# A change to a kernel

A Trainium2 kernel in raw Bass. Each change is traced through the code before it is run; then its result is given, and at the end why.

## The inputs

From the reference program:

~~~python
kernel_name = 'mk_adj_resnorm_d1_adj_r2_bd391c'
_drawn_inputs = setup_inputs
def setup_inputs(seed: int=0):
    np.random.seed(seed)
    _w = jnp.asarray
    def _rec_inputs():
        import jax
        import jax.numpy as jnp
        _gk = jax.random.key(seed)
        x = -0.0004039 + 1 * jax.random.normal(jax.random.fold_in(_gk, 1), (64, 128, 384), jnp.float32)
        _w = (1.0 + jnp.arange(128, dtype=jnp.float32)) ** (-0.5)
        _w = _w / _w.mean()
        _pij = jnp.clip(0.125 * _w[:, None] * _w[None, :], 0.0, 1.0)
        _a = jax.random.uniform(jax.random.fold_in(_gk, 2), (64, 128, 128)) < _pij
        _af = _a.astype(jnp.float32)
        adj = _af
        return (x, adj)
    x, adj = _rec_inputs()
    def _L0_gnn_setup():
        import jax, jax.numpy as jnp
        import numpy as np
        B, S, H, L = (32, 256, 384, 2)
        def _layer_norm(z, a, b, eps=0.001):
            mu = jnp.mean(z, axis=-1, keepdims=True)
            sigma = jnp.std(z, axis=-1, keepdims=True, ddof=1)
            return (z - mu) / (sigma + eps) * a + b
        key = jax.random.key(seed)
        ks = jax.random.split(key, 6)
        hidden_state = jax.random.normal(ks[0], (B, S, H), dtype=jnp.float32)
        adjacency_matrix = (jax.random.uniform(ks[1], (B, S, S)) < 0.2).astype(jnp.float32)
        W_left = 0.05 * jax.random.normal(ks[2], (L, H, H), dtype=jnp.float32)
        W_right = 0.05 * jax.random.normal(ks[3], (L, H, H), dtype=jnp.float32)
        W_lin = 0.05 * jax.random.normal(ks[4], (L, H, H), dtype=jnp.float32)
        b_lin = jnp.zeros((L, H), dtype=jnp.float32)
        ln_a = jnp.ones((L, H), dtype=jnp.float32)
        ln_b = jnp.zeros((L, H), dtype=jnp.float32)
        return {'hidden_state': hidden_state, 'adjacency_matrix': adjacency_matrix, 'W_left': W_left, 'W_right': W_right, 'W_lin': W_lin, 'b_lin': b_lin, 'ln_a': ln_a, 'ln_b': ln_b}
    _L0_gnn_all = _L0_gnn_setup()
    _L0_gnn_in = {k: v for k, v in _L0_gnn_all.items() if k in ('W_left', 'W_right', 'W_lin', 'b_lin', 'ln_a', 'ln_b')}
    del _L0_gnn_all
    return {'x': x, 'adj': adj, 'L0_gnn_W_left': _L0_gnn_in['W_left'], 'L0_gnn_W_right': _L0_gnn_in['W_right'], 'L0_gnn_W_lin': _L0_gnn_in['W_lin'], 'L0_gnn_b_lin': _L0_gnn_in['b_lin'], 'L0_gnn_ln_a': _L0_gnn_in['ln_a'], 'L0_gnn_ln_b': _L0_gnn_in['ln_b']}
def setup_inputs(seed=0):
    import zlib
    import numpy as np
    out = dict(_drawn_inputs(seed))
    spreads = {'L0_gnn_b_lin': (0.0, 0.1), 'L0_gnn_ln_a': (1.0, 0.2), 'L0_gnn_ln_b': (0.0, 0.1)}
    factors = {}
    for name, (base, spread) in spreads.items():
        noise = np.random.default_rng([zlib.crc32(name.encode()), seed]).standard_normal(out[name].shape)
        drawn = base * np.exp(spread * noise) if base else spread * noise
        out[name] = jnp.asarray(drawn.astype(out[name].dtype))
    for name, factor in factors.items():
        out[name] = (out[name] * factor).astype(out[name].dtype)
    return out
~~~

## The kernel

This version passes the check below. Parts that the changes do not touch are left out, as marked.

~~~python
from contextlib import ExitStack
from math import sqrt
import concourse.bass as bass
from concourse import mybir
ALU = mybir.AluOpType
ACT = mybir.ActivationFunctionType
F32 = mybir.dt.float32
F32R = mybir.dt.float32r
P = 128
def gnn_resnorm_kernel(nc, x, adj, w_left, w_right, w_lin, b_lin, ln_a, ln_b, out):
    B, S, H = x.shape
    L = w_left.shape[0]
    G = 4
    KC = H // P
    NO = 2 * KC
    PAIRS = B // G // 2
    HV = H + 2
    assert S == P and L == 2 and B % (2 * G) == 0
    SCALE = 1.0 / sqrt(H)
    BESSEL = sqrt(H / (H - 1))
    x_g = x.rearrange("(g q) s h -> g s q h", q=G)
    adj_g = adj.rearrange("(g q) s t -> g s q t", q=G)
    out_g = out.rearrange("(g q) s h -> g s q h", q=G)
    with ExitStack() as ctx:
        def sb(name, shape, dt=F32):
            return ctx.enter_context(nc.sbuf_tensor(name, shape, dt))
        def sem(name):
            return ctx.enter_context(nc.semaphore(name))
        w_hi = [[sb(f"w{d}{l}_hi", [P, KC, H], F32R) for d in "LR"] for l in range(L)]
        w_lo = [[sb(f"w{d}{l}_lo", [P, KC, H], F32R) for d in "LR"] for l in range(L)]
        wlin_hi = [sb(f"wlinT{l}_hi", [P, KC, H], F32R) for l in range(L)]
        wlin_lo = [sb(f"wlinT{l}_lo", [P, KC, H], F32R) for l in range(L)]
# ... lines 33 to 43 left out
        h_full = sb("h_full", [P, 2, G * P])
        adjT = [sb(f"adjT{s}", [P, G, P]) for s in range(2)]
        mask = [sb(f"mask{s}", [P, G, 2, P]) for s in range(2)]
        adj_in = [sb(f"adj_in{s}", [P, G, P]) for s in range(2)]
        x_in = [sb(f"x_in{s}", [P, G, H]) for s in range(2)]
        x_res = sb("x_res", [P, G, H])
        c_sb = [sb(f"c_sb{i}", [P, G, HV]) for i in range(2)]
        y_out = sb("y_out", [P, G, H])
        b_bc = sb("b_bc", [P, L, H])
        a1_bc = sb("a1_bc", [P, H])
        b1_bc = sb("b1_bc", [P, H])
# ... lines 55 to 57 left out
        side_of = sb("side_of", [P, 2, P])
        half = sb("half", [P, G])
        mhalf = sb("mhalf", [P, G])
# ... lines 61 to 69 left out
        fvar = sb("fvar", [P, G])
        rstd = sb("rstd", [P, G])
        def bank(name):
            return ctx.enter_context(nc.psum_tensor(name, [P, 512], F32))
        ps_v = [bank(f"ps_v{i}") for i in range(2)]
        ps_n = [bank(f"ps_n{i}") for i in range(2)]
        ps_u = [bank(f"ps_u{i}") for i in range(2)]
        ps_c = bank("ps_c")
        ps_t = bank("ps_t")
        d_x = [sem(f"d_x{s}") for s in range(2)]
        d_adj = [sem(f"d_adj{s}") for s in range(2)]
        d_xres = sem("d_xres")
        d_out = sem("d_out")
# ... lines 83 to 88 left out
        pe_w = sem("pe_w")
        act_whi = sem("act_whi")
        dve_wlo = sem("dve_wlo")
# ... lines 92 to 94 left out
        pe_n = sem("pe_n")
        pe_u = sem("pe_u")
        pe_c = sem("pe_c")
        act_h = sem("act_h")
        act_thi = sem("act_thi")
        act_at = sem("act_at")
        act_vhi = sem("act_vhi")
        act_nhi = sem("act_nhi")
        act_exp = sem("act_exp")
        act_ehi = sem("act_ehi")
        act_c = sem("act_c")
        act_norm = sem("act_norm")
        dve_tlo = sem("dve_tlo")
        dve_vb = sem("dve_vb")
        dve_nlo = sem("dve_nlo")
        dve_um = sem("dve_um")
# ... lines 111 to 120 left out
        dve_fvar = sem("dve_fvar")
# ... lines 122 to 126 left out
        pool_rstd = sem("pool_rstd")
        pool_za = sem("pool_za")
        pool_z = sem("pool_z")
        pool_mask = sem("pool_mask")
        def need(eng, s, n):
            if not isinstance(n, int) or n > 0:
                eng.wait_ge(s, n)
        def run(eng, step):
            step(-1, 3, False, True, False, False)
            for u in range(4):
                step(0, u, True, True, u > 0, False)
            with eng.Fori(1, PAIRS - 1) as pair:
                for u in range(4):
                    step(pair, u, True, True, True, u < 2)
            for u in range(4):
                step(PAIRS - 1, u, True, u < 3, True, u < 2)
            step(PAIRS, 0, False, False, True, True)
            step(PAIRS, 1, False, False, False, True)
        block = ctx.enter_context(nc.Block())
        @block.sync
        def _(sp):
# ... lines 148 to 150 left out
            def load_w(i):
                sp.dma_start(stage[i], w_src[i].rearrange("(c p) h -> p c h", p=P)).then_inc(d_w[i], 16)
# ... lines 153 to 171 left out
            def step(pair, u, this, after, before, before2):
                slot = u % 2
                if this and after and u == 0:
                    need(sp, pe_t, 3 * (4 * pair + 1))
                    sp.dma_start(x_in[0][:, :, :], x_g[2 * pair + 2]).then_inc(d_x[0], 16)
                    need(sp, pool_mask, 2 * (2 * pair + 1))
                    sp.dma_start(adj_in[0][:, :, :], adj_g[2 * pair + 2]).then_inc(d_adj[0], 16)
                pair_at = pair if isinstance(pair, int) else sp.snap(2 * pair)
                if before2:
                    need(sp, dve_y, 4 * (2 * (pair - 1) + slot + 1))
                if before2 and u == 0:
                    sp.dma_start(x_res[:, :, :], x_g[2 * pair - 1]).then_inc(d_xres, 16)
                if this and u == 1:
                    if isinstance(pair, int) and pair == 0:
                        sp.wait_ge(dve_wlo, 9)
                    sp.dma_start(x_res[:, :, :], x_g[2 * pair if isinstance(pair, int) else pair_at])\
                        .then_inc(d_xres, 16)
                if this and after and u == 0 or this and after and u == 1:
                    if u == 1:
                        need(sp, pe_t, 3 * (4 * pair + 2))
                        sp.dma_start(x_in[1][:, :, :], x_g[2 * pair + 3]).then_inc(d_x[1], 16)
                        need(sp, pool_mask, 2 * (2 * pair + 2))
                        sp.dma_start(adj_in[1][:, :, :], adj_g[2 * pair + 3]).then_inc(d_adj[1], 16)
                if before2:
                    need(sp, dve_out, 4 * (2 * (pair - 1) + slot + 1))
                    sp.dma_start(out_g[2 * (pair - 1) + slot], y_out[:, :, :]).then_inc(d_out, 16)
            def last_pair(pair, u, this, after, before, before2):
                if isinstance(pair, int) and pair == PAIRS - 1:
                    if u == 0:
                        step(pair, 0, False, False, before, before2)
                    elif u == 1:
                        sp.wait_ge(dve_y, 4 * (2 * (pair - 1) + 2))
                        sp.dma_start(x_res[:, :, :], x_g[2 * pair]).then_inc(d_xres, 16)
                        sp.wait_ge(dve_out, 4 * (2 * (pair - 1) + 2))
                        sp.dma_start(out_g[2 * (pair - 1) + 1], y_out[:, :, :]).then_inc(d_out, 16)
                else:
                    step(pair, u, this, after, before, before2)
# ... lines 209 to 211 left out
        def _(pe):
            def product3(dst, parts, first, last):
                s_hi, s_lo, m_hi, m_lo = parts
                nc.tensor.matmul(dst, s_hi, m_hi, start=first, stop=False)
                nc.tensor.matmul(dst, s_hi, m_lo, start=False, stop=False)
                return nc.tensor.matmul(dst, s_lo, m_hi, start=False, stop=last)
            def wlin_transposes(l, stage):
                pe.wait_ge(d_w[3 * l], 16)
                for c in range(KC):
                    if l > 0 or c > 0:
                        pe.wait_ge(dve_wlo, 5 * l + c)
                    for o in range(KC):
                        last = nc.tensor.transpose(ps_c[:, o * P:(o + 1) * P],
                                                   stage[:, o, c * P:(c + 1) * P], ident[:, :])
                    last.then_inc(pe_w, 1)
            def step(pair, u, this, after, before, before2):
                k = 4 * pair + u
# ... lines 229 to 231 left out
                def values(q):
                    if q == 0:
                        need(pe, dve_tlo, 3 * (k + 1))
                    need(pe, dve_vb, 4 * k + q - 1)
                    for c in range(KC):
                        last = product3(ps_v[q % 2][:, 0:H],
                                        (hT_hi[hb][:, c, q, :], hT_lo[hb][:, c, q, :],
                                         wlin_hi[layer][:, c, :], wlin_lo[layer][:, c, :]),
                                        c == 0, c == KC - 1)
                    last.then_inc(pe_v, 1)
                def projection(o):
                    ch, side = divmod(o, 2)
                    need(pe, dve_nlo, 6 * k + o - 1)
                    for c in range(KC):
                        last = product3(ps_n[o % 2][:, :],
                                        (w_hi[layer][side][:, c, ch * P:(ch + 1) * P],
                                         w_lo[layer][side][:, c, ch * P:(ch + 1) * P],
                                         hT_hi[hb][:, c, :, :], hT_lo[hb][:, c, :, :]),
                                        c == 0, c == KC - 1)
                    last.then_inc(pe_n, 1)
                def scores(q):
                    if q == 0:
                        need(pe, dve_nlo, 6 * (k + 1))
                    if q % 2 == 0:
                        need(pe, dve_um, 2 * (k - 1) + q // 2 + 1)
                    for c in range(KC):
                        last = product3(ps_u[q // 2][:, (q % 2) * 256:(q % 2) * 256 + 256],
                                        (hT_hi[hb][:, c, q, :], hT_lo[hb][:, c, q, :],
                                         n_hi[:, c, q, :, :], n_lo[:, c, q, :, :]),
                                        c == 0, c == KC - 1)
                    if q % 2:
                        last.then_inc(pe_u, 1)
                def context(q):
                    need(pe, pool_elo, 2 * (k - 1) + q // 2 + 1)
                    need(pe, pool_vlo, 4 * (k - 1) + q + 1)
                    need(pe, act_vhi, 4 * (k - 1) + q + 1)
                    need(pe, act_c, 4 * (k - 1) + q)
                    product3(ps_c[:, 0:HV], (e_hi[:, q, :], e_lo[:, q, :], v_hi[pb][:, q, :],
                                             v_lo[pb][:, q, :]), True, True).then_inc(pe_c, 1)
                def transposes(c):
                    if u in (0, 3):
                        tp = pair + (u == 3)
                        src = x_in[pb]
                        if c == 0:
                            need(pe, d_x[pb], 16 * (tp + 1))
                    else:
                        src = c_sb[pb]
                        if c == 0:
                            need(pe, act_norm, 4 * k)
                    if c:
                        if u in (0, 3):
                            need(pe, dve_tlo, 3 * (k + 1) + c)
                        else:
                            need(pe, act_h, 3 * (2 * pair + u - 1) + c)
                    elif u == 0:
                        need(pe, act_at, 2 * pair + 1)
                    elif u == 1:
                        need(pe, act_at, 2 * pair + 2)
                    elif u == 2:
                        need(pe, act_h, 3 * (2 * pair + 1))
                    else:
                        need(pe, act_h, 3 * (2 * pair + 2))
                    for q in range(G):
                        last = nc.tensor.transpose(ps_t[:, q * P:(q + 1) * P],
                                                   src[:, q, c * P:(c + 1) * P], ident[:, :])
                    last.then_inc(pe_t, 1)
                def adj_transposes():
                    if u in (0, 3):
                        tp = pair + (u == 3)
                        need(pe, d_adj[pb], 16 * (tp + 1))
                        need(pe, dve_tlo, 3 * (k + 2))
                        for q in range(G):
                            last = nc.tensor.transpose(ps_t[:, q * P:(q + 1) * P],
                                                       adj_in[pb][:, q, :], ident[:, :])
                        last.then_inc(pe_at, 1)
                if first_unit:
                    pe.wait_ge(dve_wlo, 5)
                if this:
                    values(0)
                    values(1)
                    values(2)
                if before:
                    context(0)
                if this:
                    values(3)
                if before:
                    context(1)
                if this:
                    projection(0)
                if before:
                    context(2)
                if this:
                    projection(1)
                if before:
                    context(3)
                if this:
                    for o in range(2, NO):
                        projection(o)
                if first_unit:
                    wlin_transposes(1, x_res)
                for q in range(G):
                    if after and q < KC:
                        transposes(q)
                    if after and q == KC:
                        adj_transposes()
                    if this:
                        scores(q)
            pe.wait_ge(ident_ready, 1)
            wlin_transposes(0, c_sb[0])
            run(pe, step)
        @block.scalar
        def _(act):
            def split_hi(piece_out, piece_in):
                nc.scalar.activation(piece_out, piece_in, ACT.Copy).then_inc(act_whi, 1)
            def wlin_hi_parts(l):
                for c in range(KC):
                    act.wait_ge(pe_w, KC * l + c + 1)
                    split_hi(wlin_hi[l][:, c, :], ps_c[:, 0:H])
            def w_hi_parts(l, stage):
                for side in range(2):
                    act.wait_ge(d_w[3 * l + 1 + side], 16)
                    split_hi(w_hi[l][side][:, :, :], stage[side])
            def step(pair, u, this, after, before, before2):
# ... lines 355 to 357 left out
                def exponent(p):
                    need(act, dve_us, 2 * (k - 1) + p + 1)
                    nc.scalar.activation(ex[:, p], ex[:, p], ACT.Exp, scale=SCALE).then_inc(act_exp, 1)
                def e_high(p):
                    need(act, pool_e, 2 * (k - 1) + p + 1)
                    need(act, pe_c, 4 * (k - 2) + 2 * p + 2)
                    nc.scalar.activation(e_hi[:, 2 * p:2 * p + 2, :], ex[:, p], ACT.Copy)\
                        .then_inc(act_ehi, 1)
                def v_high(q):
                    need(act, dve_vb, 4 * k + q + 1)
                    need(act, pe_c, 4 * (k - 2) + q + 1)
                    nc.scalar.activation(v_hi[hb][:, q, 0:H], vb[:, q % 2, :], ACT.Copy)\
                        .then_inc(act_vhi, 1)
                def c_copy(q):
                    need(act, pe_c, 4 * (k - 1) + q + 1)
                    if u in (0, 3):
                        pass
                    nc.scalar.activation(c_sb[pb][:, q, :], ps_c[:, 0:HV], ACT.Copy).then_inc(act_c, 1)
                def n_high(o):
                    ch, side = divmod(o, 2)
                    need(act, pe_n, 6 * k + o + 1)
                    need(act, pe_u, 2 * k)
                    nc.scalar.activation(n_hi[:, ch, :, side, :],
                                         ps_n[o % 2][:, :].rearrange("p (q i) -> p q i", q=G),
                                         ACT.Copy).then_inc(act_nhi, 1)
                def normalize(q):
                    if q == 0:
                        need(act, dve_shift, k)
                    nc.scalar.activation(c_sb[pb][:, q, 0:H], c_sb[pb][:, q, 0:H], ACT.Identity,
                                         bias=shift[:, q:q + 1], scale=gain[:, q:q + 1])\
                        .then_inc(act_norm, 1)
                def h_high(c):
                    need(act, pe_t, 3 * (k + 1) + c + 1)
                    hi = hT_hi[pb][:, c, :, :]
                    if u in (0, 3):
                        nc.scalar.activation(hi, ps_t[:, :].rearrange("p (q i) -> p q i", q=G), ACT.Copy)\
                            .then_inc(act_thi, 1)
                        return
                    n = 3 * (2 * pair + u - 1) + c + 1
                    need(act, dve_tlo, 3 * (k + 1) + c - 1)
                    nc.scalar.activation(h_full[:, c % 2, :], ps_t[:, :], ACT.Relu,
                                         bias=b0_col[:, c:c + 1], scale=a0_col[:, c:c + 1])\
                        .then_inc(act_h, 1)
                    need(act, act_h, n)
                    nc.scalar.activation(hi, h_full[:, c % 2, :].rearrange("p (q i) -> p q i", q=G),
                                         ACT.Copy).then_inc(act_thi, 1)
                def adj_copy():
                    if u in (0, 3):
                        tp = pair + (u == 3)
                        need(act, pe_at, 2 * tp + pb + 1)
                        need(act, pool_e, 2 * k)
                        nc.scalar.activation(adjT[pb][:, :, :],
                                             ps_t[:, :].rearrange("p (q i) -> p q i", q=G), ACT.Copy)\
                            .then_inc(act_at, 1)
                if before:
                    exponent(0)
                if this:
                    v_high(0)
# ... lines 416 to 421 left out
                    e_high(1)
                if this:
                    v_high(2)
                if before:
                    c_copy(0)
                if this:
                    v_high(3)
                if before:
                    c_copy(1)
                if this:
                    n_high(0)
                if before:
                    c_copy(2)
                if this:
                    n_high(1)
                if before:
                    c_copy(3)
                if this:
                    n_high(2)
                    n_high(3)
                if before:
                    for q in range(G):
                        normalize(q)
# ... lines 445 to 452 left out
                        h_high(c)
                    adj_copy()
            act.wait_ge(d_small, 16 * 5)
            wlin_hi_parts(0)
            w_hi_parts(0, [c_sb[1][:, 0:KC, 0:H], y_out[:, 0:KC, :]])
            run(act, step)
        @block.vector
        def _(dve):
            def split_lo(n, piece_out, whole, piece_hi):
                dve.wait_ge(act_whi, n)
                nc.vector.tensor_tensor(piece_out, whole, piece_hi.bitcast(F32), ALU.subtract)\
                    .then_inc(dve_wlo, 1)
            def weight_lo_parts(l, stage):
                for c in range(KC):
                    split_lo(5 * l + c + 1, wlin_lo[l][:, c, :], ps_c[:, 0:H], wlin_hi[l][:, c, :])
                for side in range(2):
                    split_lo(5 * l + 4 + side, w_lo[l][side][:, :, :], stage[side],
                             w_hi[l][side][:, :, :])
            def step(pair, u, this, after, before, before2):
# ... lines 472 to 476 left out
                def masked(p):
                    need(dve, pe_u, 2 * (k - 1) + p + 1)
                    if p == 0 and u in (1, 2):
                        need(dve, pool_mask, 2 * (2 * pair + u))
                    nc.vector.tensor_tensor(um[:, p].rearrange("p q s i -> p (q s i)"), ps_u[p][:, :],
                                            mask[pb][:, 2 * p:2 * p + 2].rearrange("p q s i -> p (q s i)"),
                                            ALU.mult).then_inc(dve_um, 1)
                    need(dve, dve_um, 2 * (k - 1) + p + 1)
                    need(dve, pool_elo, 2 * (k - 2) + p + 1)
                    nc.vector.tensor_tensor(ex[:, p], um[:, p, :, 0, :], um[:, p, :, 1, :],
                                            ALU.add).then_inc(dve_us, 1)
                def v_bias(q):
                    need(dve, pe_v, 4 * k + q + 1)
                    need(dve, pool_vlo, 4 * k + q - 1)
                    need(dve, act_vhi, 4 * k + q - 1)
                    nc.vector.tensor_tensor(vb[:, q % 2, :], ps_v[q % 2][:, 0:H], b_bc[:, layer, :],
                                            ALU.add).then_inc(dve_vb, 1)
                def n_low(o):
                    ch, side = divmod(o, 2)
                    need(dve, act_nhi, 6 * k + o + 1)
                    nc.vector.tensor_tensor(n_lo[:, ch, :, side, :],
                                            ps_n[o % 2][:, :].rearrange("p (q i) -> p q i", q=G),
                                            n_hi[:, ch, :, side, :].bitcast(F32),
                                            ALU.subtract).then_inc(dve_nlo, 1)
                def stats(q):
                    need(dve, act_c, 4 * (k - 1) + q + 1)
                    nc.vector.bn_stats(bn[:, q, :], c_sb[pb][:, q, 0:H]).then_inc(dve_bn, 1)
                def aggregate():
                    need(dve, dve_bn, 4 * k)
                    need(dve, dve_den2, k - 1)
                    nc.vector.tensor_scalar(den[:, :], c_sb[pb][:, :, H], 1e-10, 1e-3, ALU.add, ALU.mult)\
                        .then_inc(dve_den, 1)
                    for q in range(G):
                        nc.vector.bn_aggr(mv[:, q, :], bn[:, q, :]).then_inc(dve_mv, 1)
                def layernorm_scalars():
                    need(dve, pool_std, k)
                    need(dve, dve_den, k)
                    nc.vector.scalar_tensor_tensor(den2[:, :], std[:, :], BESSEL, den[:, :],
                                                   ALU.mult, ALU.add).then_inc(dve_den2, 1)
                    need(dve, dve_den2, k)
                    need(dve, act_norm, 4 * (k - 1))
                    nc.vector.reciprocal(gain[:, :], den2[:, :]).then_inc(dve_gain, 1)
                    need(dve, dve_gain, k)
                    nc.vector.scalar_tensor_tensor(shift[:, :], mv[:, :, 0], -1.0, gain[:, :],
                                                   ALU.mult, ALU.mult).then_inc(dve_shift, 1)
                def residual(q):
                    if q == 0:
                        need(dve, d_xres, 16 * (j + 1))
                    need(dve, pool_z, 4 * j + q + 1)
                    nc.vector.scalar_tensor_tensor(c_sb[hb][:, q, 0:H], c_sb[hb][:, q, 0:H], 0.0,
                                                   x_res[:, q, :], ALU.max, ALU.add).then_inc(dve_y, 1)
                    need(dve, dve_y, 4 * j + q + 1)
                    nc.vector.bn_stats(fbn[:, q, :], c_sb[hb][:, q, 0:H]).then_inc(dve_fbn, 1)
                def final_scalars():
                    for q in range(G):
                        nc.vector.bn_aggr(fmv[:, q, :], fbn[:, q, :]).then_inc(dve_fmv, 1)
                    need(dve, dve_fmv, 4 * (j + 1))
                    nc.vector.tensor_scalar(fvar[:, :], fmv[:, :, 1], 1e-5, None, ALU.add)\
                        .then_inc(dve_fvar, 1)
                def final_apply(q):
                    if q == 0:
                        need(dve, pool_rstd, j + 1)
                        need(dve, d_out, 16 * j)
                    nc.vector.tensor_scalar(y_out[:, q, :], c_sb[hb][:, q, 0:H], fmv[:, q, 0:1],
                                            rstd[:, q:q + 1], ALU.subtract, ALU.mult)\
                        .then_inc(dve_out, 1)
                def h_low(c):
                    need(dve, act_thi, 3 * (k + 1) + c + 1)
                    src = ps_t[:, :] if u in (0, 3) else h_full[:, c % 2, :]
                    nc.vector.tensor_tensor(hT_lo[pb][:, c, :, :], src.rearrange("p (q i) -> p q i", q=G),
                                            hT_hi[pb][:, c, :, :].bitcast(F32),
                                            ALU.subtract).then_inc(dve_tlo, 1)
                if before:
                    masked(0)
                if this:
                    v_bias(0)
                if before:
                    masked(1)
                if this:
                    for q in range(1, G):
                        v_bias(q)
                if before:
                    stats(0)
                if this:
                    n_low(0)
                if before:
                    stats(1)
                    stats(2)
                if this:
                    n_low(1)
                if before:
                    stats(3)
                    aggregate()
                if this:
                    n_low(2)
                if before:
                    layernorm_scalars()
                if before2:
                    residual(0)
                if this:
                    n_low(3)
                if before2:
                    residual(1)
                    residual(2)
                if this:
                    n_low(4)
                if before2:
                    residual(3)
                    need(dve, dve_fbn, 4 * (j + 1))
                if this:
                    n_low(5)
                if before2:
                    final_scalars()
                    final_apply(0)
                    final_apply(1)
                if first_unit:
                    weight_lo_parts(1, [c_sb[1][:, 0:KC, 0:H], y_out[:, 0:KC, :]])
                for c in range(KC):
                    if after:
                        h_low(c)
                if before2:
                    final_apply(2)
                    final_apply(3)
            nc.vector.memset(half[:, :], 0.5)
            nc.vector.memset(mhalf[:, :], -0.5)
            for i in range(2):
                nc.vector.memset(v_hi[i][:, :, H:HV].bitcast(F32), 1.0)
                last = nc.vector.memset(v_lo[i][:, :, H:HV].bitcast(F32), 0.0)
            last.then_inc(dve_const, 1)
            dve.wait_ge(d_small, 16 * 5)
            weight_lo_parts(0, [c_sb[1][:, 0:KC, 0:H], y_out[:, 0:KC, :]])
            run(dve, step)
        @block.gpsimd
        def _(pool):
            def step(pair, u, this, after, before, before2):
                k = 4 * pair + u
                hb, pb = u % 2, (u + 1) % 2
                j = 2 * (pair - 1) + u % 2
                i = 2 * pair + (u - 3) if u == 3 else 2 * pair - 1
                def times_adj(p):
                    need(pool, act_exp, 2 * (k - 1) + p + 1)
                    nc.gpsimd.tensor_tensor(ex[:, p], ex[:, p], adjT[pb][:, 2 * p:2 * p + 2, :], ALU.mult)\
                        .then_inc(pool_e, 1)
                def e_low(p):
                    need(pool, act_ehi, 2 * (k - 1) + p + 1)
                    need(pool, pe_c, 4 * (k - 2) + 2 * p + 2)
                    nc.gpsimd.tensor_tensor(e_lo[:, 2 * p:2 * p + 2, :], ex[:, p],
                                            e_hi[:, 2 * p:2 * p + 2, :].bitcast(F32), ALU.subtract)\
                        .then_inc(pool_elo, 1)
                def v_low(q):
                    need(pool, act_vhi, 4 * k + q + 1)
                    nc.gpsimd.tensor_tensor(v_lo[hb][:, q, 0:H], vb[:, q % 2, :],
                                            v_hi[hb][:, q, 0:H].bitcast(F32), ALU.subtract)\
                        .then_inc(pool_vlo, 1)
                if before:
                    times_adj(0)
                if this:
                    v_low(0)
                if before:
                    e_low(0)
                    times_adj(1)
                if this:
                    v_low(1)
                if before:
                    e_low(1)
                if this:
                    v_low(2)
                    v_low(3)
                if before:
                    need(pool, dve_mv, 4 * k)
                    nc.gpsimd.tensor_tensor(std[:, :], mv[:, :, 1], half[:, :], ALU.pow)\
                        .then_inc(pool_std, 1)
                if before and u in (0, 3):
                    for q in range(G):
                        need(pool, act_norm, 4 * (k - 1) + q + 1)
                        z = c_sb[pb][:, q, 0:H]
                        nc.gpsimd.tensor_tensor(z, z, a1_bc[:, :], ALU.mult).then_inc(pool_za, 1)
                        need(pool, pool_za, 4 * i + q + 1)
                        nc.gpsimd.tensor_tensor(z, z, b1_bc[:, :], ALU.add).then_inc(pool_z, 1)
                        if q == 0 and before2:
                            rstd_of(j)
                elif before2:
                    rstd_of(j)
                if after and u in (0, 3):
                    tp = pair + (u == 3)
                    need(pool, act_at, 2 * tp + pb + 1)
                    need(pool, dve_um, 2 * k)
                    for side, a in enumerate((adjT[pb], adj_in[pb])):
                        tri = side_of[:, side:side + 1, :].to_broadcast([P, G, P])
                        nc.gpsimd.tensor_tensor(mask[pb][:, :, side, :], a[:, :, :], tri, ALU.mult)\
                            .then_inc(pool_mask, 1)
            def rstd_of(j):
                need(pool, dve_fvar, j + 1)
                nc.gpsimd.tensor_tensor(rstd[:, :], fvar[:, :], mhalf[:, :], ALU.pow).then_inc(pool_rstd, 1)
            nc.gpsimd.memset(ident[:, :], 0.0).then_inc(ident0, 1)
            pool.wait_ge(ident0, 1)
            nc.gpsimd.affine_select(out=ident[:, :], in_=ident[:, :], compare_op=ALU.not_equal, fill=1.0,
                                    base=0, pattern=[[-1, P]], channel_multiplier=1).then_inc(ident_ready, 1)
            nc.gpsimd.memset(side_of[:, :, :], 1.0).then_inc(ident0, 1)
            pool.wait_ge(ident0, 2)
            nc.gpsimd.affine_select(out=side_of[:, 0, :], in_=side_of[:, 0, :], pattern=[[-1, P]],
                                    compare_op=ALU.is_ge, fill=0.0, base=0, channel_multiplier=1)\
                .then_inc(tri_ready, 1)
            nc.gpsimd.affine_select(out=side_of[:, 1, :], in_=side_of[:, 1, :], pattern=[[1, P]],
                                    compare_op=ALU.is_gt, fill=0.0, base=0, channel_multiplier=-1)\
                .then_inc(tri_ready, 1)
            pool.wait_ge(tri_ready, 2)
            pool.wait_ge(dve_const, 1)
            pool.wait_ge(d_small, 16 * 5)
            run(pool, step)
_INS = ["x", "adj", "L0_gnn_W_left", "L0_gnn_W_right", "L0_gnn_W_lin", "L0_gnn_b_lin", "L0_gnn_ln_a",
        "L0_gnn_ln_b"]
def kernel(**inputs):
# ... lines 690 to 695 left out
    for name in _INS:
        a = _np.ascontiguousarray(inputs[name])
        arrays[f"in_{name}_dram"] = a
        args.append(nc.dram_tensor(f"in_{name}_dram", a.shape, _mybir.dt.from_np(a.dtype),
                                   kind="ExternalInput").ap())
    out_shape = tuple(inputs["x"].shape)
    args.append(nc.dram_tensor("out_0_dram", out_shape, _mybir.dt.float32, kind="ExternalOutput").ap())
# ... lines 703 to 706 left out
~~~

## The check

Each version is built for the chip and then run in the instruction-level simulator with its race detector on. The run must end, and the outputs must be finite and agree with the reference within bounds. A version can fail by a data race, a semaphore race, a deadlock, NaN or inf, wrong values, a read of memory that it has not written, or a refusal by the build. The simulator fills memory that was never written with NaN and refuses most reads of bytes that still belong to an earlier tile.

## Change 1, to the kernel above

~~~diff
--- before.py
+++ after.py
@@ -76,6 +76,8 @@
         ps_u = [bank(f"ps_u{i}") for i in range(2)]
         ps_c = bank("ps_c")
         ps_t = bank("ps_t")
+        t_bank = [ps_t, ps_c, ps_t]
+        wlin_bank = [ps_c, ps_v[0], ps_v[1]]
         d_x = [sem(f"d_x{s}") for s in range(2)]
         d_adj = [sem(f"d_adj{s}") for s in range(2)]
         d_xres = sem("d_xres")
@@ -218,10 +220,12 @@
             def wlin_transposes(l, stage):
                 pe.wait_ge(d_w[3 * l], 16)
                 for c in range(KC):
-                    if l > 0 or c > 0:
-                        pe.wait_ge(dve_wlo, 5 * l + c)
+                    if l == 0 and c == 0:
+                        pe.wait_ge(act_at, 1)
+                    if l == 1 and c == 0:
+                        pe.wait_ge(dve_vb, 4)
                     for o in range(KC):
-                        last = nc.tensor.transpose(ps_c[:, o * P:(o + 1) * P],
+                        last = nc.tensor.transpose(wlin_bank[c][:, o * P:(o + 1) * P],
                                                    stage[:, o, c * P:(c + 1) * P], ident[:, :])
                     last.then_inc(pe_w, 1)
             def step(pair, u, this, after, before, before2):
@@ -249,23 +253,24 @@
                                          hT_hi[hb][:, c, :, :], hT_lo[hb][:, c, :, :]),
                                         c == 0, c == KC - 1)
                     last.then_inc(pe_n, 1)
-                def scores(q):
-                    if q == 0:
-                        need(pe, dve_nlo, 6 * (k + 1))
-                    if q % 2 == 0:
+                def scores(q, chunks):
+                    need(pe, dve_nlo, 6 * k + 2 * chunks[-1] + 2)
+                    if q % 2 == 0 and chunks[0] == 0:
                         need(pe, dve_um, 2 * (k - 1) + q // 2 + 1)
-                    for c in range(KC):
+                    for c in chunks:
                         last = product3(ps_u[q // 2][:, (q % 2) * 256:(q % 2) * 256 + 256],
                                         (hT_hi[hb][:, c, q, :], hT_lo[hb][:, c, q, :],
                                          n_hi[:, c, q, :, :], n_lo[:, c, q, :, :]),
                                         c == 0, c == KC - 1)
-                    if q % 2:
+                    if q % 2 and chunks[-1] == KC - 1:
                         last.then_inc(pe_u, 1)
                 def context(q):
                     need(pe, pool_elo, 2 * (k - 1) + q // 2 + 1)
                     need(pe, pool_vlo, 4 * (k - 1) + q + 1)
                     need(pe, act_vhi, 4 * (k - 1) + q + 1)
                     need(pe, act_c, 4 * (k - 1) + q)
+                    if q == 0 and this and u < 2:
+                        need(pe, act_at, 2 * pair + u + 1)
                     product3(ps_c[:, 0:HV], (e_hi[:, q, :], e_lo[:, q, :], v_hi[pb][:, q, :],
                                              v_lo[pb][:, q, :]), True, True).then_inc(pe_c, 1)
                 def transposes(c):
@@ -278,66 +283,67 @@
                         src = c_sb[pb]
                         if c == 0:
                             need(pe, act_norm, 4 * k)
-                    if c:
-                        if u in (0, 3):
-                            need(pe, dve_tlo, 3 * (k + 1) + c)
-                        else:
-                            need(pe, act_h, 3 * (2 * pair + u - 1) + c)
-                    elif u == 0:
-                        need(pe, act_at, 2 * pair + 1)
-                    elif u == 1:
-                        need(pe, act_at, 2 * pair + 2)
-                    elif u == 2:
-                        need(pe, act_h, 3 * (2 * pair + 1))
-                    else:
-                        need(pe, act_h, 3 * (2 * pair + 2))
+                    if c == 1:
+                        need(pe, act_c, 4 * k)
+                        if first_unit:
+                            pe.wait_ge(dve_wlo, 6)
+                    if c == 2 and u in (0, 3):
+                        need(pe, dve_tlo, 3 * (k + 1) + 1)
+                    if c == 2 and u in (1, 2):
+                        need(pe, act_h, 3 * (2 * pair + u - 1) + 1)
                     for q in range(G):
-                        last = nc.tensor.transpose(ps_t[:, q * P:(q + 1) * P],
+                        last = nc.tensor.transpose(t_bank[c][:, q * P:(q + 1) * P],
                                                    src[:, q, c * P:(c + 1) * P], ident[:, :])
                     last.then_inc(pe_t, 1)
                 def adj_transposes():
                     if u in (0, 3):
                         tp = pair + (u == 3)
                         need(pe, d_adj[pb], 16 * (tp + 1))
-                        need(pe, dve_tlo, 3 * (k + 2))
+                        need(pe, dve_tlo, 3 * (k + 1) + 2)
                         for q in range(G):
-                            last = nc.tensor.transpose(ps_t[:, q * P:(q + 1) * P],
+                            last = nc.tensor.transpose(ps_c[:, q * P:(q + 1) * P],
                                                        adj_in[pb][:, q, :], ident[:, :])
                         last.then_inc(pe_at, 1)
                 if first_unit:
+                    wlin_transposes(0, c_sb[0])
                     pe.wait_ge(dve_wlo, 5)
                 if this:
                     values(0)
                     values(1)
                     values(2)
+                    projection(0)
                 if before:
                     context(0)
                 if this:
                     values(3)
-                if before:
-                    context(1)
-                if this:
-                    projection(0)
-                if before:
-                    context(2)
-                if this:
-                    projection(1)
-                if before:
-                    context(3)
-                if this:
-                    for o in range(2, NO):
-                        projection(o)
+                for q in range(1, G):
+                    if before:
+                        context(q)
+                    if this:
+                        projection(q)
+                if this:
+                    projection(4)
+                    projection(5)
                 if first_unit:
                     wlin_transposes(1, x_res)
-                for q in range(G):
-                    if after and q < KC:
-                        transposes(q)
-                    if after and q == KC:
-                        adj_transposes()
-                    if this:
-                        scores(q)
+                if this:
+                    scores(0, (0, 1))
+                    scores(2, (0, 1))
+                if after:
+                    transposes(0)
+                    transposes(1)
+                if this:
+                    scores(0, (2,))
+                    scores(2, (2,))
+                if after:
+                    transposes(2)
+                if this:
+                    scores(1, (0, 1, 2))
+                if after:
+                    adj_transposes()
+                if this:
+                    scores(3, (0, 1, 2))
             pe.wait_ge(ident_ready, 1)
-            wlin_transposes(0, c_sb[0])
             run(pe, step)
         @block.scalar
         def _(act):
@@ -346,7 +352,7 @@
             def wlin_hi_parts(l):
                 for c in range(KC):
                     act.wait_ge(pe_w, KC * l + c + 1)
-                    split_hi(wlin_hi[l][:, c, :], ps_c[:, 0:H])
+                    split_hi(wlin_hi[l][:, c, :], wlin_bank[c][:, 0:H])
             def w_hi_parts(l, stage):
                 for side in range(2):
                     act.wait_ge(d_w[3 * l + 1 + side], 16)
@@ -370,8 +376,6 @@
                         .then_inc(act_vhi, 1)
                 def c_copy(q):
                     need(act, pe_c, 4 * (k - 1) + q + 1)
-                    if u in (0, 3):
-                        pass
                     nc.scalar.activation(c_sb[pb][:, q, :], ps_c[:, 0:HV], ACT.Copy).then_inc(act_c, 1)
                 def n_high(o):
                     ch, side = divmod(o, 2)
@@ -390,12 +394,12 @@
                     need(act, pe_t, 3 * (k + 1) + c + 1)
                     hi = hT_hi[pb][:, c, :, :]
                     if u in (0, 3):
-                        nc.scalar.activation(hi, ps_t[:, :].rearrange("p (q i) -> p q i", q=G), ACT.Copy)\
+                        nc.scalar.activation(hi, t_bank[c][:, :].rearrange("p (q i) -> p q i", q=G), ACT.Copy)\
                             .then_inc(act_thi, 1)
                         return
                     n = 3 * (2 * pair + u - 1) + c + 1
                     need(act, dve_tlo, 3 * (k + 1) + c - 1)
-                    nc.scalar.activation(h_full[:, c % 2, :], ps_t[:, :], ACT.Relu,
+                    nc.scalar.activation(h_full[:, c % 2, :], t_bank[c][:, :], ACT.Relu,
                                          bias=b0_col[:, c:c + 1], scale=a0_col[:, c:c + 1])\
                         .then_inc(act_h, 1)
                     need(act, act_h, n)
@@ -407,8 +411,11 @@
                         need(act, pe_at, 2 * tp + pb + 1)
                         need(act, pool_e, 2 * k)
                         nc.scalar.activation(adjT[pb][:, :, :],
-                                             ps_t[:, :].rearrange("p (q i) -> p q i", q=G), ACT.Copy)\
+                                             ps_c[:, :].rearrange("p (q i) -> p q i", q=G), ACT.Copy)\
                             .then_inc(act_at, 1)
+                if first_unit:
+                    wlin_hi_parts(0)
+                    w_hi_parts(0, [c_sb[1][:, 0:KC, 0:H], y_out[:, 0:KC, :]])
                 if before:
                     exponent(0)
                 if this:
@@ -422,23 +429,16 @@
                     e_high(1)
                 if this:
                     v_high(2)
+                    n_high(0)
                 if before:
                     c_copy(0)
                 if this:
                     v_high(3)
-                if before:
-                    c_copy(1)
-                if this:
-                    n_high(0)
-                if before:
-                    c_copy(2)
-                if this:
-                    n_high(1)
-                if before:
-                    c_copy(3)
-                if this:
-                    n_high(2)
-                    n_high(3)
+                for q in range(1, G):
+                    if before:
+                        c_copy(q)
+                    if this:
+                        n_high(q)
                 if before:
                     for q in range(G):
                         normalize(q)
@@ -453,8 +453,6 @@
                         h_high(c)
                     adj_copy()
             act.wait_ge(d_small, 16 * 5)
-            wlin_hi_parts(0)
-            w_hi_parts(0, [c_sb[1][:, 0:KC, 0:H], y_out[:, 0:KC, :]])
             run(act, step)
         @block.vector
         def _(dve):
@@ -464,7 +462,7 @@
                     .then_inc(dve_wlo, 1)
             def weight_lo_parts(l, stage):
                 for c in range(KC):
-                    split_lo(5 * l + c + 1, wlin_lo[l][:, c, :], ps_c[:, 0:H], wlin_hi[l][:, c, :])
+                    split_lo(5 * l + c + 1, wlin_lo[l][:, c, :], wlin_bank[c][:, 0:H], wlin_hi[l][:, c, :])
                 for side in range(2):
                     split_lo(5 * l + 4 + side, w_lo[l][side][:, :, :], stage[side],
                              w_hi[l][side][:, :, :])
@@ -542,10 +540,12 @@
                         .then_inc(dve_out, 1)
                 def h_low(c):
                     need(dve, act_thi, 3 * (k + 1) + c + 1)
-                    src = ps_t[:, :] if u in (0, 3) else h_full[:, c % 2, :]
+                    src = t_bank[c][:, :] if u in (0, 3) else h_full[:, c % 2, :]
                     nc.vector.tensor_tensor(hT_lo[pb][:, c, :, :], src.rearrange("p (q i) -> p q i", q=G),
                                             hT_hi[pb][:, c, :, :].bitcast(F32),
                                             ALU.subtract).then_inc(dve_tlo, 1)
+                if first_unit:
+                    weight_lo_parts(0, [c_sb[1][:, 0:KC, 0:H], y_out[:, 0:KC, :]])
                 if before:
                     masked(0)
                 if this:
@@ -553,47 +553,51 @@
                 if before:
                     masked(1)
                 if this:
-                    for q in range(1, G):
-                        v_bias(q)
+                    v_bias(1)
+                    v_bias(2)
+                    n_low(0)
                 if before:
                     stats(0)
                 if this:
-                    n_low(0)
+                    v_bias(3)
                 if before:
                     stats(1)
+                if this:
+                    n_low(1)
+                if before:
                     stats(2)
                 if this:
-                    n_low(1)
+                    n_low(2)
                 if before:
                     stats(3)
                     aggregate()
                 if this:
-                    n_low(2)
+                    n_low(3)
                 if before:
                     layernorm_scalars()
                 if before2:
                     residual(0)
-                if this:
-                    n_low(3)
-                if before2:
                     residual(1)
+                if this:
+                    n_low(4)
+                if before2:
                     residual(2)
-                if this:
-                    n_low(4)
-                if before2:
                     residual(3)
                     need(dve, dve_fbn, 4 * (j + 1))
                 if this:
                     n_low(5)
                 if before2:
                     final_scalars()
+                if first_unit:
+                    weight_lo_parts(1, [c_sb[1][:, 0:KC, 0:H], y_out[:, 0:KC, :]])
+                if after:
+                    h_low(0)
+                    h_low(1)
+                if before2:
                     final_apply(0)
                     final_apply(1)
-                if first_unit:
-                    weight_lo_parts(1, [c_sb[1][:, 0:KC, 0:H], y_out[:, 0:KC, :]])
-                for c in range(KC):
-                    if after:
-                        h_low(c)
+                if after:
+                    h_low(2)
                 if before2:
                     final_apply(2)
                     final_apply(3)
@@ -604,7 +608,6 @@
                 last = nc.vector.memset(v_lo[i][:, :, H:HV].bitcast(F32), 0.0)
             last.then_inc(dve_const, 1)
             dve.wait_ge(d_small, 16 * 5)
-            weight_lo_parts(0, [c_sb[1][:, 0:KC, 0:H], y_out[:, 0:KC, :]])
             run(dve, step)
         @block.gpsimd
         def _(pool):
@@ -642,32 +645,34 @@
                 if this:
                     v_low(2)
                     v_low(3)
+                if before2:
+                    affine(hb, j, k - 2, 2)
+                    affine(hb, j, k - 2, 3)
                 if before:
                     need(pool, dve_mv, 4 * k)
                     nc.gpsimd.tensor_tensor(std[:, :], mv[:, :, 1], half[:, :], ALU.pow)\
                         .then_inc(pool_std, 1)
+                if this and u < 2:
+                    need(pool, act_at, 2 * pair + u + 1)
+                    need(pool, dve_um, 2 * (k - 1))
+                    for side, a in enumerate((adjT[hb], adj_in[hb])):
+                        tri = side_of[:, side:side + 1, :].to_broadcast([P, G, P])
+                        nc.gpsimd.tensor_tensor(mask[hb][:, :, side, :], a[:, :, :], tri, ALU.mult)\
+                            .then_inc(pool_mask, 1)
                 if before and u in (0, 3):
-                    for q in range(G):
-                        need(pool, act_norm, 4 * (k - 1) + q + 1)
-                        z = c_sb[pb][:, q, 0:H]
-                        nc.gpsimd.tensor_tensor(z, z, a1_bc[:, :], ALU.mult).then_inc(pool_za, 1)
-                        need(pool, pool_za, 4 * i + q + 1)
-                        nc.gpsimd.tensor_tensor(z, z, b1_bc[:, :], ALU.add).then_inc(pool_z, 1)
-                        if q == 0 and before2:
-                            rstd_of(j)
-                elif before2:
-                    rstd_of(j)
-                if after and u in (0, 3):
-                    tp = pair + (u == 3)
-                    need(pool, act_at, 2 * tp + pb + 1)
-                    need(pool, dve_um, 2 * k)
-                    for side, a in enumerate((adjT[pb], adj_in[pb])):
-                        tri = side_of[:, side:side + 1, :].to_broadcast([P, G, P])
-                        nc.gpsimd.tensor_tensor(mask[pb][:, :, side, :], a[:, :, :], tri, ALU.mult)\
-                            .then_inc(pool_mask, 1)
-            def rstd_of(j):
-                need(pool, dve_fvar, j + 1)
-                nc.gpsimd.tensor_tensor(rstd[:, :], fvar[:, :], mhalf[:, :], ALU.pow).then_inc(pool_rstd, 1)
+                    affine(pb, i, k - 1, 0)
+                if before2:
+                    need(pool, dve_fvar, j + 1)
+                    nc.gpsimd.tensor_tensor(rstd[:, :], fvar[:, :], mhalf[:, :], ALU.pow)\
+                        .then_inc(pool_rstd, 1)
+                if before and u in (0, 3):
+                    affine(pb, i, k - 1, 1)
+            def affine(buf, group, unit, q):
+                need(pool, act_norm, 4 * unit + q + 1)
+                z = c_sb[buf][:, q, 0:H]
+                nc.gpsimd.tensor_tensor(z, z, a1_bc[:, :], ALU.mult).then_inc(pool_za, 1)
+                need(pool, pool_za, 4 * group + q + 1)
+                nc.gpsimd.tensor_tensor(z, z, b1_bc[:, :], ALU.add).then_inc(pool_z, 1)
             nc.gpsimd.memset(ident[:, :], 0.0).then_inc(ident0, 1)
             pool.wait_ge(ident0, 1)
             nc.gpsimd.affine_select(out=ident[:, :], in_=ident[:, :], compare_op=ALU.not_equal, fill=1.0,
~~~

### Trace

1. Hunks in order.
 - New lists `t_bank = [ps_t, ps_c, ps_t]` and `wlin_bank = [ps_c, ps_v[0], ps_v[1]]`.
 - `wlin_transposes`: per-chunk `dve_wlo` waits go; `act_at` 1 or `dve_vb` 4 at c=0.
 - `scores(q, chunks)`: split groups in `ps_u`, wait `dve_nlo` 6k+2·last+2.
 - `context(0)`: extra `act_at` wait for u<2.
 - `transposes`: c=0 loses its bank waits; c=1 waits `act_c` 4k; c=2 waits for chunk 0's reader.
 - `adj_transposes`: bank `ps_c`, wait `dve_tlo` 3(k+1)+2.
 - PE order: projection(0) early, scores interleaved, layer-0 weights inside step (0,0).
 - ACT and DVE: same reordering and banks. `final_apply` moves among `h_low`.
 - Pool: mask moves one step later, onto `hb`; the affine is split 0,1 in step k and 2,3 in step k+1.

2. Bank `ps_t`. `transposes(0)` has no wait for the bank: can chunk 2 of step k-1 still be unread? Its readers are `h_high(2)` and, for u in (0,3), `h_low(2)`. `values(0)` on the same PE queue waits `dve_tlo` 3(k+1), the last `h_low` of step k-1, which itself waited `act_thi`. At k=0 this is 3, supplied by step -1. Only step -1 has `after` without `this`, and there the bank is fresh. Chunk 2 waits `dve_tlo` 3(k+1)+1, or `act_h` 3(2·pair+u-1)+1. At pair 1, u=1 that is 7, exactly what `h_high(0)` signals with n=7.

3. Bank `ps_c`, within a step. `context(q)` waits `act_c` 4(k-1)+q. `transposes(1)` waits `act_c` 4k: k=1 gives 4, the fourth `c_copy` of unit 0. `adj_transposes` follows chunk 1 and waits `dve_tlo` 3(k+1)+2, so `h_low(1)` has read; at k=-1 that is 2, met by two `h_low` calls.

4. Bank `ps_c`, across steps. After u=3 or u=0 the last writer is the adjacency transpose. `context(0)` in u=0 waits `act_at` 2·pair+1, in u=1 2·pair+2. `adj_copy` of step (pair-1,3) brings 2·pair+1 and that of (pair,0) brings 2·pair+2. After u=1 or 2 the last writer is chunk 1; `values(0)`'s `dve_tlo` wait covers its Relu read. In step (PAIRS,0) `this` is false, but step (PAIRS-1,3) had `after` false, so only contexts used the bank and `act_c` 4(k-1) suffices.

5. Start-up. Step -1 leaves `act_at` = 1; `wlin_transposes(0)` waits for it before writing `ps_c`. Chunks 1 and 2 use fresh `ps_v` banks. `pe.wait_ge(dve_wlo, 5)` precedes `values(0)`. `pe_w` still counts 1, 2, 3, as ACT expects. Layer 1: `dve_vb` 4 means all four `v_bias` reads are over, and `ps_c` was last read under `dve_wlo` 1. Does `transposes(1)` overwrite layer 1's `ps_c`? It waits `dve_wlo` 6 = 5+0+1, the subtraction of that chunk. Step 1's `values(0)` waits `dve_tlo` 6; those `h_low` calls follow `weight_lo_parts(1)` on the Vector queue, which the Trainium skill calls strict FIFO, so chunks in `ps_v` are read.

6. Start-up inputs. Step -1 now precedes the layer-0 weights, so x and adj must arrive without waiting on `dve_wlo`. The prologue of sync is left out; no printed line shows such a wait. Staging in `c_sb[0]`, `c_sb[1]` and `y_out` is not written by step -1, which writes `hT_hi[0]`, `hT_lo[0]` and `adjT[0]`. ACT's `first_unit` definition is also in omitted lines; DVE and PE use that name in printed code.

7. Split scores. Can another start clear the open group? Issue order is q0 chunks 0,1; q2 chunks 0,1; transposes 0,1; q0 chunk 2; q2 chunk 2; then q1 and q3. q0 and q2 sit in `ps_u[0]` and `ps_u[1]`. The skill page on PSUM says a first matmul clears the written bits of the whole bank, and q1 starts in `ps_u[0]` only after q0's last add. The transposes go to other banks. `(0,1)` waits `dve_nlo` 6k+4 (parts 0 to 3), `(2,)` waits 6k+6. `pe_u` still rises twice per unit, in order q1 and q3, matching `masked(p)`. Overwrite of `ps_u` waits `dve_um` 2k-1 and 2k before q0 and q2.

8. Values/projection cycle on k=1. PE: values 0,1,2 and projection(0), needing `dve_nlo` 5 from step 0. ACT runs `v_high(2)`, `n_high(0)` (`pe_n` 7, `pe_u` 2), then `c_copy(0)`. DVE runs `v_bias(2)`, `n_low(0)`, `stats(0)`, `v_bias(3)`. `values(3)` follows `context(0)` on PE, needing `dve_vb` 6, already given. `c_copy(0)` does not need `v_high(3)`. Projection(2) needs `dve_nlo` 7 from `n_low(0)`. Projections 4 and 5 need 9 and 10 from `n_low(2)` and `n_low(3)`, both before `layernorm_scalars`. No cycle.

9. Masks. Step (pair,0) writes `mask[0]` from `adjT[0]`, group 2·pair, after `act_at` 2·pair+1; u=1 writes `mask[1]` after 2·pair+2. Its old reader is unit k-2, masked in step k-1, so `dve_um` 2(k-1) is exact. The next readers, steps u=1 and 2, wait `pool_mask` 2(2·pair+u): at pair 1, 6 and 8, the counts of groups 2 and 3. Sync's refill of `adj_in[0]` waits 2(2·pair+1) and `adj_in[1]` waits 2(2·pair+2), the same masks. Those masks need no later sync transfer: before them stand affine 2,3 and `std`, whose `dve_mv` 4k comes before the residual.

10. Split affine. At (0,3), i=0, k=3: buffer 0, unit 2, tiles 0,1; `pool_za` 1,2. At (1,0), k=4, j=0, hb=0: unit k-2=2, tiles 2,3; counts 3,4. Then i=1, buffer 1, counts 5,6; (1,1) has j=1, counts 7,8. Step (PAIRS,1) completes the last group. `residual(2)` waits `pool_z` 4j+3, from the same pool step, before `std`. Is `c_sb[hb]` overwritten meanwhile? `c_copy` in that step writes `c_sb[pb]`.

11. Tail of the step. `rstd_of` sits after affine 0 and waits `dve_fvar` j+1; `final_scalars` needs only tiles from affine 2,3 issued earlier. `final_apply(0)` follows `h_low(1)`; `h_low(1)` needs `pe_t` and `act_thi`, whose PE waits name `act_c` and, for `c_sb`, `act_norm` only. `d_out` 16j concerns the preceding store. `adj_copy` over `adjT[pb]` waits `pool_e` 2k, after the last `times_adj` on it, and its mask read lies earlier in the pool program and was consumed by `masked`.

12. Forecast. No printed access lacks an order. The riskiest new one is the sharing of `ps_c` between contexts, chunk 1 and the adjacency transpose, closed by `need(pe, act_at, 2 * pair + u + 1)` and `need(pe, act_c, 4 * k)`. The remaining risk is the omitted sync prologue, where a load order could hang. A pass is expected.

Verdict before the run: it passes the check (chance of passing: 87 in 100).

### Result

The version passed the check.

## Why change 1 passed

A near version failed with a data race:

~~~text
PsumBankConflict: PSUM bank conflict (core 0): Activation READ(ps_n0) and the earlier PE WRITE(ps_n0) both use PSUM bank 2, partitions 0-31, and nothing orders them: the earlier instruction is PE instruction #121 and engine Activation is only synchronized with PE instructions through #106.
Prior Instruction I-324 :  PE Matmult out=[dt.float32@ps_n0_set+256:[[512, 128], [1, 128]]] in=[dt.float32@ident_set:[[128, 128], [1, 128]], dt.float32@x_res_set+896:[[1536, 128], [1, 128]]] start_tensor_calc=True stop_tensor_calc=True is_transpose=True tile_size=(128, 128) tile_position=(0, 0)  update:S[pe_w]++1
[cut]
~~~

From that version to this one:

~~~diff
--- before.py
+++ after.py
@@ -78,5 +78,5 @@
         ps_t = bank("ps_t")
         t_bank = [ps_t, ps_c, ps_t]
-        wlin_bank = [ps_c, ps_n[0], ps_n[1]]
+        wlin_bank = [ps_c, ps_v[0], ps_v[1]]
         d_x = [sem(f"d_x{s}") for s in range(2)]
         d_adj = [sem(f"d_adj{s}") for s in range(2)]
@@ -223,4 +223,6 @@
                     if l == 0 and c == 0:
                         pe.wait_ge(act_at, 1)
+                    if l == 1 and c == 0:
+                        pe.wait_ge(dve_vb, 4)
                     for o in range(KC):
                         last = nc.tensor.transpose(wlin_bank[c][:, o * P:(o + 1) * P],
~~~

The easiest place to break is the start-up borrowing of banks for the layer-1 `wlin_transposes`. `wlin_bank` sends chunks 1 and 2 to `ps_v[0]` and `ps_v[1]`, whose last contents are `values(2)` and `values(3)`. Their only readers are the `v_bias` calls, and `pe.wait_ge(dve_vb, 4)` holds PE until all four are done.

The near version used `ps_n[0]` and `ps_n[1]` with no such wait. The message's PE write, at `x_res_set+896` and `ps_n0_set+256`, is chunk 1, o = 2 (2·384+128 and 2·128). `projection(4)` last filled `ps_n[0]`, and `projection(5)` waits only for `dve_nlo` 4, so nothing holds the transpose until `n_high(4)` has read. The ids fit: the six transposes that end at #121 and the nine matmuls of `projection(5)` before them leave #106, likely the last matmul of `projection(4)`, whose `pe_n` 5 the Activation read awaited.

The rule comes from the message and the Trainium skill's PSUM page: two engines on one bank and quadrant must be ordered.

The way back is closed too. `values(0)` of unit 1 waits for `dve_tlo` 6, signalled after `weight_lo_parts(1, ...)` on the same Vector queue.

On a chip. No chip run of this version is shown, and a pass in the simulator leaves that open.

The trace in hindsight. Step 5 decided it: `dve_vb` 4 covers every read of both borrowed banks, although step 12 named `ps_c` as the riskiest place.

Step 11 has two false phrases. "needs only tiles from affine 2,3": `final_scalars` aggregates all four tiles, 0 and 1 coming from the previous pool step. "name `act_c` and, for `c_sb`, `act_norm` only": the transposes also wait on `d_x` for u = 0 and 3, and the scores ahead of them on the PE queue wait on `dve_nlo` 6k+4 and `dve_um`. Neither adds a cycle.

Step 6 rested on the left-out sync prologue and on ACT's unseen `first_unit`; the pass settles both doubts for the simulator.

To carry over. When one-off start-up work borrows a PSUM bank in the middle of a step, find the last readers of that bank's earlier contents and check that the writer's waits cover them, as `dve_vb` 4 does here.
